# A change to a kernel

A Trainium2 kernel in raw Bass. Each change is traced through the code before it is run; then its result is given, and at the end why.

## The inputs

From the reference program:

~~~python
kernel_name = 'mk_xattn_seq_d2_seqx_r8_a2e3fc'
~~~

The reference program's inputs, by name, type and shape:

~~~text
x: float32 [4, 256, 256]
ctx_2048: float32 [4, 64, 256]
mask_Bx1xSxS2_ff0: float32 [4, 1, 256, 64]
L0_xattn_Wq: float32 [256, 256]
L0_xattn_bq: float32 [256]
L0_xattn_Wk: float32 [256, 64]
L0_xattn_bk: float32 [64]
L0_xattn_Wv: float32 [256, 64]
L0_xattn_bv: float32 [64]
L0_xattn_Wo: float32 [256, 256]
L0_xattn_bo: float32 [256]
L0_xattn_gamma: float32 [256]
L0_xattn_beta: float32 [256]
L1_xattn_ln1_scale: float32 [256]
L1_xattn_ln1_offset: float32 [256]
L1_xattn_wq1: float32 [256, 2048]
L1_xattn_bq1: float32 [2048]
L1_xattn_wk1: float32 [256, 2048]
L1_xattn_bk1: float32 [2048]
L1_xattn_wv1: float32 [256, 2048]
L1_xattn_bv1: float32 [2048]
L1_xattn_wo1: float32 [2048, 256]
L1_xattn_bo1: float32 [256]
L1_xattn_bias_k1: float32 [1, 1, 16, 128]
L1_xattn_bias_v1: float32 [1, 1, 16, 128]
L1_xattn_ln2_scale: float32 [256]
L1_xattn_ln2_offset: float32 [256]
L1_xattn_wq2: float32 [256, 2048]
L1_xattn_bq2: float32 [2048]
L1_xattn_wk2: float32 [256, 2048]
L1_xattn_bk2: float32 [2048]
L1_xattn_wv2: float32 [256, 2048]
L1_xattn_bv2: float32 [2048]
L1_xattn_wo2: float32 [2048, 256]
L1_xattn_bo2: float32 [256]
L1_xattn_bias_k2: float32 [1, 1, 16, 128]
L1_xattn_bias_v2: float32 [1, 1, 16, 128]
L1_xattn_ln_mlp_scale: float32 [256]
L1_xattn_ln_mlp_offset: float32 [256]
L1_xattn_w_fc1: float32 [256, 1024]
L1_xattn_b_fc1: float32 [1024]
L1_xattn_w_fc2: float32 [1024, 256]
L1_xattn_b_fc2: float32 [256]
~~~

## The kernel

This version passes the check below. Parts that the changes do not touch are left out, as marked.

~~~python
from contextlib import ExitStack
import concourse.bass as bass
from concourse import mybir
F32, F32R = mybir.dt.float32, mybir.dt.float32r
ALU = mybir.AluOpType
ACT = mybir.ActivationFunctionType
AX_X = mybir.AxisListType.X
P = 128
B, S, S2, D = 4, 256, 64, 256
DC = D // P
TILES = B * S // P
NH, KVH, HD = 32, 8, 8
# ... lines 13 to 16 left out
LAYERS, H, K = 2, 16, 128
# ... lines 18 to 22 left out
FC = F // P
HALF = 4
# ... lines 25 to 36 left out
BATCHES = ((0, 2), (0, HALF), (HALF, HALF))
BATCH_END = (2, 2 + HALF, 2 + 2 * HALF)
def build(nc, x_tok, xT_d, ctxT_d, mask_d, w0_d, cols0_d, rows_d, heads_d, bo_d, ln_d, fc1_d, bfc1_d, fc2_d,
          blockmask_d, ident_d, out_d):
    with ExitStack() as ctx:
# ... lines 42 to 55 left out
        X = sb("X", [P, TILES, D])
# ... lines 57 to 63 left out
        stats4, mv4 = sb("stats4", [P, HALF, 6]), sb("mv4", [P, HALF, 2])
        ve4, rstd4 = sb("ve4", [P, HALF]), sb("rstd4", [P, HALF])
# ... lines 66 to 85 left out
        z0 = sb("z0", [P, D])
        z1 = sb("z1", [P, D])
        ring = [sb(f"ring{w}", [P, W_N]) for w in range(SLOTS)]
        cols_hi = [sb(f"cols_hi{w}", [P, 4], F32R) for w in range(SLOTS)]
        cols_lo = [sb(f"cols_lo{w}", [P, 4], F32R) for w in range(SLOTS)]
        kTh = sb("kTh", [P, CK + 2], F32R)
        kTl = sb("kTl", [P, CK + 2], F32R)
        vTh = sb("vTh", [P, CK], F32R)
        bqh = sb("bqh", [P, P], F32R)
        vTl = over("vTl", [P, CK], "wk_rep")[:]
        bql = over("bql", [P, P], "wk_rep", CK)[:]
        ctxh = sb("ctxh", [P, DC, CK], F32R)
        ctxl = over("ctxl", [P, DC, CK], "ctxT")
        AC = sb("AC", [P, DC + 1, B, H, S2])
        ACb = sb("ACb", [P, DC + 1, H])
        VW = sb("VW", [P, B, HP, D])
        VWb = sb("VWb", [H + 1, D])
        ln_all = sb("ln_all", [P, (LAYERS + 1) * 4])
        xn = [sb(f"xn{i}", [P, D]) for i in range(HALF)]
        hT = [sb(f"hT{i}", [P, DC, P]) for i in range(2)]
        sx = sb("sx", [P, H, KEYS])
        pxm = sb("pxm", [P, 2, H * KEYS])
        px = pxm[:, 0, :].rearrange("p (h t) -> p h t", t=KEYS)
        pm = pxm[:, 1, 0:H * S2].rearrange("p (h t) -> p h t", t=S2)
        wh0 = [over(f"wh0_{w}", [P, W_COL], "pxm", w * H * KEYS) for w in range(2)]
        wh = [wh0 + wh0, [over(f"wh1_{w}", [P, W_COL], "scores_sb", w * W_COL) for w in range(SLOTS - 1)]
              + [over("wh1_3", [P, W_COL], "w0")]]
        wl = [over(f"wl{w}", [P, W_COL], f"ring{w}") for w in range(SLOTS)]
        pmb = sb("pmb", [P, H + 1])
        mx = sb("mx", [P, H])
        sm = sb("sm", [P, H])
        rs = sb("rs", [P, H])
        pT = pT0[:, 0:HP, :]
        pTb = sb("pTb", [H + 1, P])
        fc1 = sb("fc1", [P, DC, F])
        bfc1 = sb("bfc1", [P, FC])
# ... lines 122 to 127 stand in the diff
        gelu = over("gelu", [P, GELUS, HALF * P], "AC", FC * HALF * P, F32)
        s_banks = pb("s_banks", [P, 4, 512])
        bank4 = pb("bank4", [P, 512])
        bank5 = pb("bank5", [P, 512])
        bank6 = pb("bank6", [P, 512])
        bank7 = pb("bank7", [P, 512])
        s0_ps = s_banks[:, 0, :]
        pT0_ps = s_banks[:, 1, :]
        o0_ps = s_banks[:, 2, 0:NH * VO]
        oT0_ps = s_banks[:, 3, 0:D]
        wo0_ps = s_banks[:, 3, 256:256 + D]
        q0_ps = [s_banks[:, 3, c * S:(c + 1) * S] for c in range(DC)]
        first_hT_ps = [s_banks[:, 3, i * D:(i + 1) * D] for i in range(2)]
        kT_ps = [bank4[:, 0:CK], s_banks[:, 0, 0:CK]]
        vT_ps = [bank4[:, 256:256 + CK], s_banks[:, 3, 0:CK]]
        vwb_ps = [bank4[0:H, 0:D], bank6[0:H, 0:D]]
        vw_ps = bank5[:, :].rearrange("p (b d) -> p b d", b=2)
        ac_banks = [[bank6, bank7], [s_banks[:, 1, :], s_banks[:, 2, :], bank4]]
        def ac_ps(layer, w, j):
            return ac_banks[layer][(w + j) % 2 if layer == 0 else j][:, 0:CK + 2]
        sx_ps = s_banks[:, 0:2, :]
        sxb_ps = s_banks[:, 2, 0:H]
        pTb_ps = s_banks[0:H + 1, 3, 0:P]
# ... lines 151 to 157 stand in the diff
        ctx_in, w0_in, x_in, xt0_in, xt_in, mask_in, const_in, rows_in, mlp_in = (
            sem(n) for n in ("ctx_in", "w0_in", "x_in", "xt0_in", "xt_in", "mask_in", "const_in", "rows_in", "mlp_in"))
        out_done = sem("out_done")
        fills = sem("fills")
        wkrep_done = sem("wkrep_done")
        ln_stats, ln_mv, ln_eps, ln_rstd, ln_done = (
            sem(n) for n in ("ln_stats", "ln_mv", "ln_eps", "ln_rstd", "ln_done"))
        bqs_done, kT0_mm, kT0_out, v0_mm, v0_out, q0_mm, q0_out, kblk_done = (
            sem(n) for n in ("bqs_done", "kT0_mm", "kT0_out", "v0_mm", "v0_out", "q0_mm", "q0_out", "kblk_done"))
        s0_mm, sc0_done, mx0_done, sub0_done, exp0_done = (
            sem(n) for n in ("s0_mm", "sc0_done", "mx0_done", "sub0_done", "exp0_done"))
        pT0_mm, pT0_out, pv0_mm, rden0_done, o0_done, oT0_mm, oT0_out, wo0_mm, y0_done = (
            sem(n) for n in ("pT0_mm", "pT0_out", "pv0_mm", "rden0_done", "o0_done", "oT0_mm", "oT0_out",
                             "wo0_mm", "y0_done"))
        xbo_done, z1_done, x1_done = (sem(n) for n in ("xbo_done", "z1_done", "x1_done"))
        w_in = [sem(f"w_in{w}") for w in range(SLOTS)]
        bo_in = sem("bo_in")
        kT_mm, kT_out, vT_mm, vT_out, headcols, ac_mm, ac_out, bqk_out = (
            sem(n) for n in ("kT_mm", "kT_out", "vT_mm", "vT_out", "headcols", "ac_mm", "ac_out", "bqk_out"))
        kTh_out, vTh_out, w_hi, w_lo, w_lo_dve, ctx_hi, ctx_lo = (
            sem(n) for n in ("kTh_out", "vTh_out", "w_hi", "w_lo", "w_lo_dve", "ctx_hi", "ctx_lo"))
        vw_mm, vw_out_dve, vw_out_act, vwb_mm, vwb_out = (
            sem(n) for n in ("vw_mm", "vw_out_dve", "vw_out_act", "vwb_mm", "vwb_out"))
        vwb_zero = sem("vwb_zero")
        hT_mm, hT_out, s_mm, sx_done, mx_done, sub_done, exp_done, sm_done, rs_done, pm_done = (
            sem(n) for n in ("hT_mm", "hT_out", "s_mm", "sx_done", "mx_done", "sub_done", "exp_done", "sm_done",
                             "rs_done", "pm_done"))
        half_mm, half_sx, half_mx, half_sub, half_exp, half_sm, half_rs, half_pm = (
            sem(n) for n in ("half_mm", "half_sx", "half_mx", "half_sub", "half_exp", "half_sm", "half_rs", "half_pm"))
        pT_mm, pT_out, o_mm, x_done = (sem(n) for n in ("pT_mm", "pT_out", "o_mm", "x_done"))
        hTm_mm, hTm_out, g_mm, g_out, y_mm, y_done = (
            sem(n) for n in ("hTm_mm", "hTm_out", "g_mm", "g_out", "y_mm", "y_done"))
        xb2_done = sem("xb2_done")
        fc_hi, fc_lo, hTm_hi, hTm_lo, g_hi, g_lo = (
            sem(n) for n in ("fc_hi", "fc_lo", "hTm_hi", "hTm_lo", "g_hi", "g_lo"))
        m_stats, m_mv, m_eps, m_rstd, m_done = (sem(n) for n in ("m_stats", "m_mv", "m_eps", "m_rstd", "m_done"))
        def fc_quarter(q):
            if q < DC:
                return fc1l[:, q], fc1[:, q], fc1h[:, q]
            at = slice((q - DC) * FC // 2, (q - DC + 1) * FC // 2)
            return fc2l[:, at], fc2[:, at], fc2h[:, at]
        block = ctx.enter_context(nc.Block())
        ROUNDS = LAYERS * H // SLOTS
# ... lines 201 to 233 left out
        def _(pool):
# ... lines 235 to 267 left out
            def x_plus_bo(i):
                at = X[:, bass.ds(i, 1), :].rearrange("p a d -> p (a d)")
                pool.tensor_tensor(at, at, rows[:, 0:D], ALU.add).then_inc(xbo_done, 1)
            def gamma_beta(i):
                pool.wait_ge(ln_done, i + 1)
                pool.tensor_tensor(z1[:], z0[:], rows[:, D:2 * D], ALU.mult).then_inc(z1_done, 1)
                pool.wait_ge(z1_done, i + 1)
                pool.tensor_tensor(pool_carrier[:], ones[:, 0:1], ones[:, 0:1], ALU.mult)
                pool.tensor_tensor(X[:, bass.ds(i, 1), :].rearrange("p a d -> p (a d)"), z1[:], rows[:, 2 * D:3 * D],
                                   ALU.add).then_inc(x1_done, 1)
            def low_parts(h, w, layer=0):
                pool.wait_ge(w_hi, 2 * h + 2)
                n = W_COL if layer == 0 else W_POOL
                pool.tensor_tensor(wl[w][:, 0:n], ring[w][:, 0:n], wh[layer][w][:, 0:n].bitcast(F32), ALU.subtract)\
                    .then_inc(w_lo, 1)
                pool.tensor_tensor(cols_lo[w][:], ring[w][:, W_COL:W_N], cols_hi[w][:].bitcast(F32),
                                   ALU.subtract).then_inc(w_lo, 1)
# ... lines 285 to 315 left out
            for c in range(DC):
                pool.wait_ge(ctx_hi, c + 1)
                pool.wait_ge(v0_mm, 1)
                pool.tensor_tensor(ctxl[:, c], ctxT[:, c], ctxh[:, c].bitcast(F32), ALU.subtract).then_inc(ctx_lo, 1)
            pool.wait_ge(const_in, 32)
            pool.wait_ge(kT0_out, DC)
            pair0(0, first=True)
            with pool.Fori(1, B - 1) as b:
                pair0(b)
            pair0(B - 1, last=True)
            rstd_of(TILES - 1, eps0[:])
            gamma_beta(TILES - 1)
            with pool.Fori(2, TILES + 1) as n:
                rstd_of(ln_of1(n), eps1[:])
            low_parts(H, 0, 1)
            head_columns(H, 0)
            rstd_of(ln_of1(TILES + 1), eps1[:])
            low_parts(H + 1, 1, 1)
            with pool.Fori(SLOTS, LAYERS * SLOTS - 1) as r:
                for w in range(SLOTS):
                    head_columns(r * SLOTS + w + 1, (w + 1) % SLOTS)
                    low_parts(r * SLOTS + w + 2, (w + 2) % SLOTS, 1)
            for w in range(1, SLOTS):
                head_columns(LAYERS * H - SLOTS + w, w)
                if w + 1 < SLOTS:
                    low_parts(LAYERS * H - SLOTS + w + 1, w + 1, 1)
            for n in range(TILES + 2, TILES + 6):
                rstd_of(ln_of1(n), eps1[:])
                q = n - TILES - 2
                pool.wait_ge(fc_hi, q + 1)
                low, w, high = fc_quarter(q)
                pool.tensor_tensor(low, w, high.bitcast(F32), ALU.subtract).then_inc(fc_lo, 1)
            for n in range(TILES + 6, LAYERS * TILES):
                rstd_of(ln_of1(n), eps1[:])
# ... lines 350 to 356 stand in the diff
            for half in range(TILES // HALF):
                batch_rstd(half + 1)
                for i in range(half * HALF, (half + 1) * HALF):
                    hTm_low(i)
                pool.wait_ge(m_done, BATCH_END[half + 1])
                for i in range(half * HALF, (half + 1) * HALF):
                    x_plus_b2(i)
        @block.scalar
        def _(act):
            act.dma_start(cols0[:], cols0_d).then_inc(const_in, 16)
            act.dma_start(blockmask[:], blockmask_d).then_inc(const_in, 16)
            act.dma_start(xT[:, :, 0:S], xT_d[:, :, 0:S]).then_inc(xt0_in, 16)
            for c in range(DC):
                act.wait_ge(ctx_in, 16)
                nc.scalar.copy(ctxh[:, c], ctxT[:, c]).then_inc(ctx_hi, 1)
            act.wait_ge(const_in, 32)
            nc.scalar.mul(bq_s[:], cols0[:, 0:DC], SCALE0).then_inc(bqs_done, 1)
            for c in range(DC):
                act.wait_ge(kT0_mm, c + 1)
                nc.scalar.activation(kT0[:, c], s_banks[:, c, 0:CK], ACT.Identity,
                                     bias=cols0[:, DC + c:DC + c + 1]).then_inc(kT0_out, 1)
            def q_out(b):
                if some(b):
                    act.wait_ge(s0_mm, 2 * QUARTERS * b)
                act.wait_ge(q0_mm, DC * b + DC)
                for c in range(DC):
                    nc.scalar.activation(qT0[:, c], q0_ps[c], ACT.Identity, bias=bq_s[:, c:c + 1],
                                         scale=SCALE0).then_inc(q0_out, 1)
            def exp0(i, p):
                act.wait_ge(sub0_done, i + 1)
                nc.scalar.activation(sc0[p], sc0[p], ACT.Exp).then_inc(exp0_done, 1)
            def pT0_copy(i, g):
# ... lines 389 to 391 left out
                nc.scalar.copy(pT0[:, 4 * g:4 * g + 4], pT0_ps.rearrange("p (j t) -> p j t", j=4))\
                    .then_inc(pT0_out, 1)
            def oT0_copy(i):
                act.wait_ge(oT0_mm, i + 1)
                nc.scalar.copy(oT0[:], oT0_ps.rearrange("p (c t) -> p c t", c=DC)).then_inc(oT0_out, 1)
            def high_parts(h, w, layer=0):
# ... lines 398 to 400 left out
                nc.scalar.copy(wh[layer][w][:], ring[w][:, 0:W_COL]).then_inc(w_hi, 1)
                nc.scalar.copy(cols_hi[w][:], ring[w][:, W_COL:W_N]).then_inc(w_hi, 1)
# ... lines 403 to 414 left out
            def bqk_copy(h, hh, w, layer=0):
                act.wait_ge(ac_mm, 3 * h + DC + 1)
                ps = ac_ps(layer, w, DC)
                nc.scalar.copy(AC[:, DC, :, hh, :].rearrange("p b a t -> p b (a t)"),
                               ps[:, 0:CK].rearrange("p (b t) -> p b t", b=B)).then_inc(bqk_out, 1)
                nc.scalar.copy(ACb[:, DC, hh], ps[:, CK:CK + 1]).then_inc(bqk_out, 1)
            def vw_odd(h, hp, w):
                act.wait_ge(vw_mm, h + 1)
                rows_to = slice(S2 * (w % 2), S2 * (w % 2) + S2)
                nc.scalar.copy(VW[rows_to, 1::2, hp, :], vw_ps[S2:P]).then_inc(vw_out_act, 1)
            def hT_out_of(ps, n, p, layer):
                at = 4 * layer
                for c in range(DC):
                    nc.scalar.activation(hT[p][:, c], ps[:, c * P:(c + 1) * P], ACT.Identity,
                                         bias=ln_all[:, at + DC + c:at + DC + c + 1],
                                         scale=ln_all[:, at + c:at + c + 1]).then_inc(hT_out, 1)
# ... lines 431 to 464 left out
            high_parts(0, 0)
            q_out(0)
            kT_copy(0, 0)
            exp0(0, 0)
            tile0(0, 0, first=True)
            tile0(0, 1, first=True)
            with act.Fori(1, B - 1) as b:
                tile0(b, 0)
                tile0(b, 1)
            tile0(B - 1, 0, last=True)
            tile0(B - 1, 1, last=True)
            def hT_copies(n, p, layer):
                act.wait_ge(hT_mm, n + 1)
                act.wait_ge(s_mm, n - 1)
                hT_out_of(hT_ps, n, p, layer)
            def exp1(n):
                act.wait_ge(sub_done, n + 1)
                nc.scalar.activation(px[:], sx[:], ACT.Exp, scale=SCALE1).then_inc(exp_done, 1)
            def pT_copies(n):
                for g in range(2):
                    act.wait_ge(pT_mm, 3 * n + g + 1)
                    if g == 0 and some(n):
                        act.wait_ge(o_mm, n)
                    nc.scalar.copy(pT[:, 4 * g:4 * g + 4], pT_ps[g][:, :].rearrange("p (j t) -> p j t", j=4))\
                        .then_inc(pT_out, 1)
                act.wait_ge(pT_mm, 3 * n + 3)
                nc.scalar.copy(pTb[:], pTb_ps).then_inc(pT_out, 1)
            def hTm_copies(i):
                act.wait_ge(hTm_mm, i + 2)
                at = 4 * LAYERS
                for t in range(i, i + 2):
# ... lines 496 to 506 stand in the diff
                nc.scalar.copy(high, w).then_inc(fc_hi, 1)
            def attention(layer):
                def pair(n, first=False, last=False):
                    for p in range(2):
                        if last and p == 0 and layer + 1 < LAYERS:
                            high_parts((layer + 1) * H, 0, layer + 1)
                        if last and p == 1 and layer + 1 < LAYERS:
                            kT_copy((layer + 1) * H, 0, layer + 1)
                            high_parts((layer + 1) * H + 1, 1, layer + 1)
                        if first and p == 0:
                            act.wait_ge(half_sub, layer + 1)
                            nc.scalar.activation(px[:, 0:HP], sx[:, 0:HP], ACT.Exp, scale=SCALE1).then_inc(half_exp, 1)
                            act.wait_ge(sub_done, n + 1)
# ... lines 520 to 525 stand in the diff
                            if first and layer + 1 == LAYERS:
                                fc_high(2 * p)
                                fc_high(2 * p + 1)
# ... lines 529 to 535 stand in the diff
                    oT0_copy(TILES - 1)
                vw_odd((layer + 1) * H - 1, HP - 1, SLOTS - 1)
                pair(n0, first=True)
                with act.Fori(1, B - 1) as b:
                    pair(b * 2 + n0)
                pair(n0 + TILES - 2, last=True)
            attention(0)
            def round1(r, last=False):
                for w in range(SLOTS):
                    h, at = r * SLOTS + w, (r - SLOTS) * SLOTS + w
                    if not (last and w >= SLOTS - 2):
                        high_parts(h + 2, (w + 2) % SLOTS, 1)
                    bqk_copy(h, bass.ds(at, 1), w, 1)
                    if not (last and w == SLOTS - 1):
                        kT_copy(h + 1, (w + 1) % SLOTS, 1)
                        vw_odd(h, (r - SLOTS) * 2 + w // 2, w)
                        vT_copy(h + 1, (w + 1) % SLOTS, 1)
            vT_copy(H, 0, 1)
            with act.Fori(SLOTS, LAYERS * SLOTS - 1) as r:
                round1(r)
            round1(LAYERS * SLOTS - 1, last=True)
# ... lines 557 to 564 stand in the diff
                        act.wait_ge(g_lo, k - GELUS + 1)
                    nc.scalar.activation(gelu[:, k % GELUS], g_ps[f % 2], ACT.Gelu, bias=bfc1[:, f:f + 1])\
                        .then_inc(g_out, 1)
        @block.vector
        def _(dve):
            dve.wait_ge(w0_in, 16)
            for c in range(DC):
                nc.vector.tensor_copy(
                    wk_rep[:, c].rearrange("p (k g d) -> p k g d", k=KVH, g=G),
                    w0[:, c, D:D + KVH * HD].rearrange("p (k d) -> p k d", k=KVH).unsqueeze(2)
                    .to_broadcast([P, KVH, G, HD])).then_inc(wkrep_done, 1)
            dve.wait_ge(const_in, 32)
            for c in range(DC):
                dve.wait_ge(kT0_out, c + 1)
                nc.vector.tensor_tensor(
                    kblk[:, c], kT0[:, c, 0:S2].unsqueeze(1).to_broadcast([P, NHC, S2]),
                    blockmask[:, :].unsqueeze(2).to_broadcast([P, NHC, S2]), ALU.mult).then_inc(kblk_done, 1)
            def tile_of(i):
                return X[:, bass.ds(i, 1), :].rearrange("p a d -> p (a d)")
            def ln_moments(x, n):
                if some(n):
                    dve.wait_ge(ln_done, n)
                nc.vector.bn_stats(stats[:], x).then_inc(ln_stats, 1)
                dve.wait_ge(ln_stats, n + 1)
                nc.vector.tensor_copy(carrier[:], stats[:, 0:1])
                nc.vector.bn_aggr(mv[:], stats[:]).then_inc(ln_mv, 1)
            def ln_normal(out, x, n):
                dve.wait_ge(ln_rstd, n + 1)
                nc.vector.tensor_scalar(out, x, mv[:, 0:1], rstd[:], ALU.subtract, ALU.mult).then_inc(ln_done, 1)
            def batch_moments(k):
                first, n = BATCHES[k]
                done = BATCH_END[k] - n
                if k:
                    dve.wait_ge(m_mv, done)
                for j in range(n):
                    nc.vector.bn_stats(stats4[:, j, :], tile_of(first + j)).then_inc(m_stats, 1)
                if k:
                    dve.wait_ge(m_done, done)
                for j in range(n):
                    dve.wait_ge(m_stats, done + j + 1)
                    nc.vector.bn_aggr(mv4[:, j, :], stats4[:, j, :]).then_inc(m_mv, 1)
            def batch_normal(k):
                first, n = BATCHES[k]
                dve.wait_ge(m_rstd, k + 1)
                for j in range(n):
                    if k == 1:
                        dve.wait_ge(hT_mm, LAYERS * TILES)
                    elif k == 2:
                        dve.wait_ge(hTm_mm, j + 1)
                    nc.vector.tensor_scalar(xn[j][:], tile_of(first + j), mv4[:, j, 0:1], rstd4[:, j:j + 1],
                                            ALU.subtract, ALU.mult).then_inc(m_done, 1)
# ... lines 616 to 628 left out
            def sub0(i, p):
                dve.wait_ge(mx0_done, i + 1)
                nc.vector.tensor_tensor(
                    sc0[p].rearrange("p (h t) -> p h t", t=S2), sc0[p].rearrange("p (h t) -> p h t", t=S2),
                    mx0[:].unsqueeze(2).to_broadcast([P, NH, S2]), ALU.subtract).then_inc(sub0_done, 1)
# ... lines 634 to 649 left out
            def normal0(i):
                if some(i):
                    dve.wait_ge(z1_done, i)
                ln_normal(z0[:], y0[:], i)
# ... lines 654 to 659 left out
            def kT_low(h, w, layer=0):
                dve.wait_ge(kTh_out, h + 1)
                nc.vector.scalar_tensor_tensor(kTl[:, 0:CK], kT_ps[layer], ring[w][:, W_COL:W_COL + 1],
                                               kTh[:, 0:CK].bitcast(F32), ALU.add, ALU.subtract).then_inc(kT_out, 1)
            def vT_low(h, w, layer=0):
                dve.wait_ge(vTh_out, h + 1)
                nc.vector.scalar_tensor_tensor(vTl, vT_ps[layer], ring[w][:, W_COL + 3:W_COL + 4],
                                               vTh[:].bitcast(F32), ALU.add, ALU.subtract).then_inc(vT_out, 1)
            def low_parts(h, w):
                dve.wait_ge(w_hi, 2 * h + 1)
                nc.vector.tensor_tensor(wl[w][:, W_POOL:], ring[w][:, W_POOL:W_COL],
                                        wh[1][w][:, W_POOL:].bitcast(F32), ALU.subtract).then_inc(w_lo_dve, 1)
# ... lines 672 to 681 left out
            def tile0(b, p, first=False, last=False):
# ... lines 683 to 692 left out
                if not next_tile:
                    dve.wait_ge(x1_done, 2)
                    batch_moments(0)
# ... lines 696 to 710 left out
                if not next_tile:
                    batch_normal(0)
# ... lines 713 to 733 left out
            v_ps = s_banks[:, 2, 0:B * KVH * HD].rearrange("p (b k d) -> p b k d", b=B, k=KVH)
            bv = rows[:, 4 * D:].rearrange("p (k d) -> p k d", k=KVH).unsqueeze(1).to_broadcast([P, B, KVH, HD])
            for half in range(2):
                part = slice(S2 * half, S2 * half + S2)
                nc.vector.tensor_tensor(vblk[part, :, :, VO * half:VO * half + HD], v_ps[part], bv[part], ALU.add)\
# ... lines 739 to 746 left out
            def scores_out(n, b):
                dve.wait_ge(s_mm, n + 1)
                nc.vector.tensor_tensor(
                    sx[:, :, 0:S2], sx_ps.rearrange("p r (j t) -> p (r j) t", t=S2),
                    AC[:, DC, bass.ds(b, 1)].rearrange("p a h t -> p (a h) t"), ALU.add).then_inc(sx_done, 1)
                nc.vector.tensor_tensor(sx[:, :, S2:KEYS], sxb_ps.unsqueeze(2), ACb[:, DC, :].unsqueeze(2), ALU.add)\
                    .then_inc(sx_done, 1)
                dve.wait_ge(sx_done, 2 * n + 2)
                nc.vector.tensor_reduce(mx[:], sx[:], AX_X, ALU.max).then_inc(mx_done, 1)
                dve.wait_ge(mx_done, n + 1)
                nc.vector.tensor_tensor(sx[:], sx[:], mx[:].unsqueeze(2).to_broadcast([P, H, KEYS]), ALU.subtract)\
# ... lines 758 to 771 left out
            def first_tile(layer, between):
                n = layer * TILES
                h0, h1 = slice(0, HP), slice(HP, H)
                def add_bqk(h, half, done):
                    nc.vector.tensor_tensor(sx[:, h, 0:S2], sx_ps[:, half].rearrange("p (j t) -> p j t", t=S2),
# ... lines 777 to 779 left out
                def subtract(h, done):
                    nc.vector.tensor_tensor(sx[:, h, :], sx[:, h, :], mx[:, h].unsqueeze(2).to_broadcast([P, HP, KEYS]),
                                            ALU.subtract).then_inc(done, 1)
# ... lines 783 to 791 left out
                nc.vector.tensor_tensor(sx[:, :, S2:KEYS], sxb_ps.unsqueeze(2), ACb[:, DC, :].unsqueeze(2), ALU.add)\
                    .then_inc(sx_done, 1)
                add_bqk(h0, 0, half_sx)
                dve.wait_ge(sx_done, 2 * n + 1)
# ... lines 796 to 798 left out
                add_bqk(h1, 1, sx_done)
                dve.wait_ge(half_mx, layer + 1)
                subtract(h0, half_sub)
                dve.wait_ge(sx_done, 2 * n + 2)
                maximum(h1, mx_done)
                dve.wait_ge(mx_done, n + 1)
                subtract(h1, sub_done)
                between()
                dve.wait_ge(half_exp, layer + 1)
                total(h0, half_sm)
                dve.wait_ge(half_sm, layer + 1)
                nc.vector.reciprocal(rs[:, h0], sm[:, h0]).then_inc(half_rs, 1)
                if some(n):
                    dve.wait_ge(pT_mm, 3 * n)
                dve.wait_ge(half_rs, layer + 1)
                divide(h0, half_pm)
                dve.wait_ge(exp_done, n + 1)
                total(h1, sm_done)
                dve.wait_ge(sm_done, n + 1)
                nc.vector.reciprocal(rs[:, h1], sm[:, h1]).then_inc(rs_done, 1)
                dve.wait_ge(rs_done, n + 1)
                divide(h1, pm_done)
            def x_add(n, i):
                dve.wait_ge(o_mm, n + 1)
                nc.vector.tensor_tensor(tile_of(i), tile_of(i), o_ps, ALU.add).then_inc(x_done, 1)
            def attention(layer):
                n0 = layer * TILES
                heads = layer * H + H
                def pair(b, first=False, last=False):
                    for p in range(2):
                        i = 2 * b + p
                        n = n0 + i
                        mlp = last and layer + 1 == LAYERS
                        ahead = p if last else i + 2
                        if first and p == 0:
                            def last_head():
                                if layer == 0:
                                    vwb_add(heads - 1, layer)
                                vw_even(heads - 1, HP - 1, SLOTS - 1)
                            first_tile(layer, last_head)
                            if layer == 0:
# ... lines 840 to 850 stand in the diff
                            kT_low(heads, 0, layer + 1)
                        if not (first and p == 0):
                            sums(n)
                        if not mlp:
                            dve.wait_ge(hT_mm, n + 1)
                            ln_normal(xn[p][:], tile_of(ahead), ln_of1(n + 2))
                        if not (first and p == 0):
                            weights(n)
                        if last and p == 1 and not mlp:
                            low_parts(heads, 0)
                            low_parts(heads + 1, 1)
                            for j in range(DC):
# ... lines 863 to 870 stand in the diff
                pair(B - 1, last=True)
                if layer + 1 < LAYERS:
                    x_add(n0 + TILES - 1, TILES - 1)
            attention(0)
            dve.wait_ge(x_done, TILES)
            nc.vector.memset(VWb[0:H, :], 0.0).then_inc(vwb_zero, 1)
            dve.wait_ge(vwb_zero, 1)
            def round1(r, last=False):
                for w in range(SLOTS):
                    h, at = r * SLOTS + w, (r - SLOTS) * SLOTS + w
                    if not (last and w >= SLOTS - 2):
                        low_parts(h + 2, (w + 2) % SLOTS)
                    if not (last and w == SLOTS - 1):
                        kT_low(h + 1, (w + 1) % SLOTS, 1)
                    vwb_add(h, 1)
                    if not (last and w == SLOTS - 1):
                        vw_even(h, (r - SLOTS) * 2 + w // 2, w)
                        ac_copy(h + 1, bass.ds(at + 1, 1), (w + 1) % SLOTS, 0, 1)
                        vT_low(h + 1, (w + 1) % SLOTS, 1)
                        ac_copy(h + 1, bass.ds(at + 1, 1), (w + 1) % SLOTS, 1, 1)
            vT_low(H, 0, 1)
            with dve.Fori(SLOTS, LAYERS * SLOTS - 1) as r:
                round1(r)
            round1(LAYERS * SLOTS - 1, last=True)
            attention(1)
            def gelu_parts(k):
                f = k % FC
                dve.wait_ge(g_out, k + 1)
                if k == FC:
                    dve.wait_ge(y_mm, HALF)
                nc.vector.tensor_copy(gTh[:, f], gelu[:, k % GELUS]).then_inc(g_hi, 1)
                dve.wait_ge(g_hi, k + 1)
                nc.vector.tensor_tensor(gTl[:, f], gelu[:, k % GELUS], gTh[:, f].bitcast(F32), ALU.subtract)\
# ... lines 904 to 910 left out
            x_add(LAYERS * TILES - 1, TILES - 1)
            dve.wait_ge(x_done, LAYERS * TILES)
            batch_moments(2)
            gelu_parts(2)
            batch_normal(2)
            for f in range(3, FC):
                gelu_parts(f)
            for i in range(HALF):
# ... lines 919 to 921 left out
            for i in range(HALF, TILES):
                y_out(i)
        @block.tensor
        def _(pe):
# ... lines 926 to 933 left out
            for _ in range(WARM_UPS):
                mm(bank7[:, 0:P], ones[:], ones[:])
# ... lines 936 to 938 left out
            for m in range(DC):
                for c in range(DC):
                    last = mm(s_banks[:, m, 0:CK], wk_rep[:, c, m * P:(m + 1) * P], ctxT[:, c], c, DC)
# ... lines 942 to 955 left out
            for b in range(B):
                for half in range(2):
                    for c in range(DC):
                        last = mm(s_banks[S2 * half:S2 * half + S2, 2, b * KVH * HD:(b + 1) * KVH * HD],
# ... lines 960 to 962 left out
            def s0(i, p, q):
# ... lines 964 to 970 left out
                c, half = q // 2, q % 2
                mm(s0_ps, qT0[:, c, p * P:(p + 1) * P],
                   kblk[:, c, half * QH:(half + 1) * QH, :].rearrange("p h t -> p (h t)")).then_inc(s0_mm, 1)
# ... lines 974 to 1008 left out
            def col(layer, w, at, n=P):
                return wh[layer][w][:, at:at + n], wl[w][:, at:at + n]
# ... lines 1011 to 1027 left out
            def ac(h, w, j, layer=0):
# ... lines 1029 to 1033 left out
                elif layer == 1:
                    pe.wait_ge(bqk_out, 2 * h)
                elif j == DC:
                    pe.wait_ge(ac_out, 4 * h + 2)
                elif some(h):
# ... lines 1039 to 1048 left out
            def vw(h, w, layer=0):
# ... lines 1050 to 1053 left out
                for pair_of in range(2):
                    at = slice(pair_of * P, (pair_of + 1) * P)
                    last = mm3(vw_ps[:, pair_of], (vTh[:, at], vTl[:, at]), col(layer, w, W_O, D),
# ... lines 1057 to 1127 left out
            def hT_turn_ahead(n, p):
                pe.wait_ge(hT_out, DC * n)
                hT_turn(hT_ps, n, p)
            def scores(n, p, b):
                pe.wait_ge(hT_out, DC * n + DC)
                if some(n):
                    pe.wait_ge(sx_done, 2 * n)
                for half in range(2):
                    for c in range(DC):
                        mm(sx_ps[:, half], hT[p][:, c],
                           AC[:, c, bass.ds(b, 1), half * HP:(half + 1) * HP, :].rearrange("p a h t -> p (a h t)"),
                           c, DC)
                for c in range(DC):
                    last = mm(sxb_ps, hT[p][:, c], ACb[:, c, :], c, DC)
                last.then_inc(s_mm, 1)
            def first_scores(layer):
                n = layer * TILES
                pe.wait_ge(hT_out, DC * n + DC)
                if some(n):
                    pe.wait_ge(sx_done, 2 * n)
                for c in range(DC):
                    mm(sxb_ps, hT[0][:, c], ACb[:, c, :], c, DC)
                for half in range(2):
                    for c in range(DC):
                        last = mm(sx_ps[:, half], hT[0][:, c],
                                  AC[:, c, 0, half * HP:(half + 1) * HP, :].rearrange("p h t -> p (h t)"), c, DC)
                    last.then_inc(s_mm if half else half_mm, 1)
            def weights_turn(n, first=False):
                if first:
                    pe.wait_ge(half_pm, n // TILES * 2 + 2)
                else:
                    pe.wait_ge(pm_done, 2 * n + 2)
                if some(n):
                    pe.wait_ge(pT_out, 3 * n)
                for g in range(2):
                    if first and g == 1:
                        pe.wait_ge(pm_done, 2 * n + 2)
                    for j in range(4):
                        hp = 4 * g + j
                        last = nc.tensor.transpose(pT_ps[g][:, j * P:(j + 1) * P],
                                                   pm[:, 2 * hp:2 * hp + 2, :].rearrange("p h t -> p (h t)"), ident[:])
                    last.then_inc(pT_mm, 1)
                if first:
                    pe.wait_ge(y0_done, TILES)
                nc.tensor.transpose(pTb_ps, pmb[:], ident[:]).then_inc(pT_mm, 1)
            def values(n, b, halfway=None):
                if some(n):
                    pe.wait_ge(x_done, n)
                for hp in range(HP):
                    if halfway and hp == HP // 2:
                        halfway()
                    if hp % 4 == 0:
                        pe.wait_ge(pT_out, 3 * n + hp // 4 + 1)
                    mm(o_ps, pT[:, hp], VW[:, bass.ds(b, 1), hp, :].rearrange("p a d -> p (a d)"), hp, HP + 1)
                pe.wait_ge(pT_out, 3 * n + 3)
                mm(o_ps, pTb[:], VWb[:], HP, HP + 1).then_inc(o_mm, 1)
# ... lines 1184 to 1197 stand in the diff
                if f == 0:
                    pe.wait_ge(fc_lo, 4)
                    pe.wait_ge(hTm_lo, (half + 1) * HALF)
                if half or f >= 2:
                    pe.wait_ge(g_out, half * FC + f - 1)
                for c in range(DC):
                    w, t = slice(f * P, (f + 1) * P), slice(half * HALF * P, (half + 1) * HALF * P)
                    last = mm3(g_ps[f % 2], (fc1h[:, c, w], fc1l[:, c, w]), (hTmh[:, c, t], hTml[:, c, t]), c, DC)
                last.then_inc(g_mm, 1)
            def attention(layer):
                n0 = layer * TILES
                heads = layer * H + H
                def pair(b, first=False, last=False):
                    n = n0 + 2 * b
# ... lines 1212 to 1217 stand in the diff
                                pe.wait_ge(vwb_out, heads)
                                pe.wait_ge(vw_out_dve, heads)
                                pe.wait_ge(vw_out_act, heads)
                                pe.wait_ge(bo_in, 16 * layer + 16)
                        elif not last:
                            scores(n + 2, 0, b + 1)
                        elif not mlp:
# ... lines 1225 to 1242 stand in the diff
                if layer == 0:
                    pe.wait_ge(o0_done, TILES)
                first_scores(layer)
                if layer == 0:
                    pe.wait_ge(hT_out, 2 * DC)
                    turn_o0(TILES - 1, 1, B)
                    vwb(heads - 1, SLOTS - 1, layer)
                vw(heads - 1, SLOTS - 1, layer)
                if layer == 0:
                    wo0(TILES - 1)
                pair(0, first=True)
                with pe.Fori(1, B - 1) as b:
                    pair(b)
                pair(B - 1, last=True)
            attention(0)
            def round1(r, last=False):
                for w in range(SLOTS):
                    h = r * SLOTS + w
                    ac(h, w, DC, 1)
                    if not (last and w == SLOTS - 1):
                        keys(h + 1, (w + 1) % SLOTS, 1)
                    pe.wait_ge(x_done, TILES)
                    vwb(h, w, 1)
                    if not (last and w == SLOTS - 1):
                        vw(h, w, 1)
                        vals(h + 1, (w + 1) % SLOTS, 1)
                        for j in range(DC):
                            ac(h + 1, (w + 1) % SLOTS, j, 1)
            vals(H, 0, 1)
            with pe.Fori(SLOTS, LAYERS * SLOTS - 1) as r:
                round1(r)
            round1(LAYERS * SLOTS - 1, last=True)
# ... lines 1275 to 1282 stand in the diff
                    if i >= 2:
                        pe.wait_ge(y_done, i - 1)
                    for f in range(FC):
                        if j == 0:
                            pe.wait_ge(g_lo, half * FC + f + 1)
                        t = slice(j * P, (j + 1) * P)
                        last = mm3(y_ps[i % 2], (gTh[:, f, t], gTl[:, f, t]), (fc2h[:, f], fc2l[:, f]), f, FC)
                    last.then_inc(y_mm, 1)
def kernel(**inputs):
    import numpy as np
    import concourse.bacc as _bacc
    from concourse.bass_utils import run_bass_kernel_spmd as _run
    a = {n: np.asarray(v) for n, v in inputs.items()}
    def columns(v):
        return v.reshape(-1, P).T
    def rows_by_chunk(w):
        return w.reshape(DC, P, -1).transpose(1, 0, 2)
    x, c = a["x"], a["ctx_2048"]
    p0, p1 = "L0_xattn_", "L1_xattn_"
    bk_rep = np.broadcast_to(a[p0 + "bk"].reshape(KVH, 1, HD), (KVH, G, HD)).reshape(-1)
    heads = np.zeros((LAYERS, H, P, W_N), np.float32)
    for i in range(LAYERS):
        def get(name):
            return a[f"{p1}{name}{i + 1}"]
        for at, name in ((W_K, "wk"), (W_V, "wv")):
            heads[i, :, :, at:at + D] = get(name).reshape(DC, P, H, K).transpose(2, 1, 0, 3).reshape(H, P, D)
        heads[i, :, :, W_QT:W_QT + D] = get("wq").reshape(D, H, K).transpose(1, 2, 0)
        heads[i, :, :, W_O:W_O + D] = get("wo").reshape(H, K, D)
        for h in range(H):
            heads[i, h, :, W_BV + h] = get("bias_v").reshape(H, K)[h]
        for j, name in enumerate(("bk", "bq", "bias_k", "bv")):
            heads[i, :, :, W_COL + j] = get(name).reshape(H, K)
# ... lines 1315 to 1317 left out
    arrays = {
# ... lines 1319 to 1325 left out
        "heads": heads.reshape(LAYERS * H, P, W_N),
        "bo": np.stack([a[f"{p1}bo{i + 1}"] for i in range(LAYERS)]),
# ... lines 1328 to 1346 left out
~~~

## The check

Each version is built for the chip and then run in the instruction-level simulator with its race detector on. The run must end, and the outputs must be finite and agree with the reference within bounds. A version can fail by a data race, a semaphore race, a deadlock, NaN or inf, wrong values, a read of memory that it has not written, or a refusal by the build. The simulator fills memory that was never written with NaN and refuses most reads of bytes that still belong to an earlier tile.

## Change 1, to the kernel above

~~~diff
--- before.py
+++ after.py
@@ -122,6 +122,7 @@
         fc2 = over("fc2", [P, FC, D], "kblk", 0, F32)
         fc1h, fc1l = over("fc1h", [P, DC, F], "ring0"), over("fc1l", [P, DC, F], "fc1")
         fc2h, fc2l = over("fc2h", [P, FC, D], "ring2"), over("fc2l", [P, FC, D], "kblk")
+        hTm = [z[:].rearrange("p (c t) -> p c t", c=DC) for z in (z0, z1)]
         hTmh, hTml = over("hTmh", [P, DC, B * S], "xT"), over("hTml", [P, DC, B * S], "mask")
         gTh, gTl = over("gTh", [P, FC, HALF * P], "scores_sb"), over("gTl", [P, FC, HALF * P], "AC")
         GELUS = 4
@@ -151,7 +152,7 @@
         pT_ps = [bank4, bank5]
         o_ps = bank6[:, 0:D]
         hT_ps = bank7[:, 0:D]
-        hTm_ps = [bank7[:, 0:D], bank7[:, D:2 * D], s_banks[:, 2, 0:D], s_banks[:, 2, D:2 * D]]
+        hTm_ps = [[bank7, bank7, bank7, s_banks[:, 2, :]][i // 2][:, i % 2 * D:(i % 2 + 1) * D] for i in range(TILES)]
         g_ps = [s_banks[:, 0, :], s_banks[:, 1, :]]
         y_ps = [bank4[:, 0:D], bank5[:, 0:D]]
         ident_in, bv_in, ln_in = (sem(n) for n in ("ident_in", "bv_in", "ln_in"))
@@ -350,7 +351,7 @@
             def hTm_low(i):
                 pool.wait_ge(hTm_hi, i + 1)
                 at = slice(i * P, (i + 1) * P)
-                pool.tensor_tensor(hTml[:, :, at], hT[i % 2][:], hTmh[:, :, at].bitcast(F32), ALU.subtract)\
+                pool.tensor_tensor(hTml[:, :, at], hTm[i % 2], hTmh[:, :, at].bitcast(F32), ALU.subtract)\
                     .then_inc(hTm_lo, 1)
             def x_plus_b2(i):
                 pool.tensor_tensor(X[:, i, :], X[:, i, :], rows[:, 3 * D:4 * D], ALU.add).then_inc(xb2_done, 1)
@@ -496,11 +497,11 @@
                     if t >= 2:
                         act.wait_ge(hTm_lo, t - 1)
                     for c in range(DC):
-                        nc.scalar.activation(hT[t % 2][:, c], hTm_ps[t % HALF][:, c * P:(c + 1) * P],
+                        nc.scalar.activation(hTm[t % 2][:, c], hTm_ps[t][:, c * P:(c + 1) * P],
                                              ACT.Identity, bias=ln_all[:, at + DC + c:at + DC + c + 1],
                                              scale=ln_all[:, at + c:at + c + 1]).then_inc(hTm_out, 1)
                     act.wait_ge(hTm_out, DC * (t + 1))
-                    nc.scalar.copy(hTmh[:, :, t * P:(t + 1) * P], hT[t % 2][:]).then_inc(hTm_hi, 1)
+                    nc.scalar.copy(hTmh[:, :, t * P:(t + 1) * P], hTm[t % 2]).then_inc(hTm_hi, 1)
             def fc_high(q):
                 act.wait_ge(mlp_in, 48)
                 low, w, high = fc_quarter(q)
@@ -520,6 +521,8 @@
                             nc.scalar.activation(px[:, HP:], sx[:, HP:], ACT.Exp, scale=SCALE1).then_inc(exp_done, 1)
                         else:
                             exp1(n + p)
+                        if last and p == 0 and layer + 1 == LAYERS:
+                            hTm_copies(0)
                         pT_copies(n + p)
                         if not last:
                             hT_copies(n + p + 2, p, layer)
@@ -529,7 +532,6 @@
                         elif layer + 1 < LAYERS:
                             hT_copies(n + p + 2, p, layer + 1)
                         elif p == 0:
-                            hTm_copies(0)
                             hTm_copies(2)
                 n0 = layer * TILES
                 if layer == 0:
@@ -557,8 +559,8 @@
             attention(1)
             for half in range(TILES // HALF):
                 for f in range(FC):
-                    if half == 0 and f in (4, 6):
-                        hTm_copies(f)
+                    if half == 0 and f >= 6:
+                        hTm_copies(2 * f - 8)
                     k = half * FC + f
                     act.wait_ge(g_mm, k + 1)
                     if k >= GELUS:
@@ -840,11 +842,13 @@
                                 residual0(TILES - 1)
                                 normal0(TILES - 1)
                         else:
+                            if mlp and p == 0:
+                                batch_moments(1)
                             scores_out(n, b)
                         if layer == 0 and first and p == 1:
                             dve.wait_ge(x1_done, TILES)
                         if mlp and p == 0:
-                            batch_moments(1)
+                            batch_normal(1)
                         if not mlp:
                             ln_moments(tile_of(ahead), ln_of1(n + 2))
                         if last and p == 1 and not mlp:
@@ -863,8 +867,6 @@
                                 ac_copy(heads, slice(0, 1), 0, j, layer + 1)
                         if not (first and p == 0):
                             x_add(n - 1, i - 1)
-                        if mlp and p == 0:
-                            batch_normal(1)
                 pair(0, first=True)
                 with dve.Fori(1, B - 1) as b:
                     pair(b)
@@ -1184,14 +1186,14 @@
             def hTm_turn(i):
                 if i == 0:
                     pe.wait_ge(hT_out, LAYERS * TILES * DC)
-                elif i == 2:
+                elif i < 6:
+                    pe.wait_ge(hTm_out, DC * i)
+                else:
                     pe.wait_ge(sx_done, 2 * LAYERS * TILES)
-                else:
-                    pe.wait_ge(hTm_out, DC * (i - 2))
                 for t in range(i, i + 2):
                     pe.wait_ge(m_done, BATCH_END[0] + t + 1)
                     for c in range(DC):
-                        last = nc.tensor.transpose(hTm_ps[t % HALF][:, c * P:(c + 1) * P],
+                        last = nc.tensor.transpose(hTm_ps[t][:, c * P:(c + 1) * P],
                                                    xn[t % HALF][:, c * P:(c + 1) * P], ident[:])
                     last.then_inc(hTm_mm, 1)
             def fc1_product(half, f):
@@ -1212,6 +1214,8 @@
                     mlp = last and layer + 1 == LAYERS
                     for p in range(2):
                         if p == 0:
+                            if mlp:
+                                hTm_turn(0)
                             scores(n + 1, 1, b)
                             if first:
                                 pe.wait_ge(bqk_out, 2 * heads)
@@ -1225,18 +1229,19 @@
                             for j in range(DC):
                                 ac(heads, 0, j, layer + 1)
                         weights_turn(n + p, first and p == 0)
-                        if not mlp:
+                        late = first and p == 0
+                        if not mlp and not late:
                             hT_turn_ahead(n + p + 2, p)
                         if last and p == 0 and not mlp:
                             pe.wait_ge(sx_done, 2 * n + 4)
                             keys(heads, 0, layer + 1)
                         if mlp and p == 0:
-                            hTm_turn(0)
-                            values(n + p, b, halfway=lambda: hTm_turn(2))
+                            hTm_turn(2)
+                            values(n + p, b)
                             for f in range(2):
                                 fc1_product(0, f)
                         else:
-                            values(n + p, b)
+                            values(n + p, b, halfway=(lambda: hT_turn_ahead(n + 2, 0)) if late else None)
                 pe.wait_ge(ac_out, 4 * heads)
                 pe.wait_ge(vwb_out, heads - 1)
                 pe.wait_ge(vT_out, heads)
@@ -1275,8 +1280,8 @@
             attention(1)
             for half in range(TILES // HALF):
                 for f in range(0 if half else 2, FC):
-                    if half == 0 and f in (4, 6):
-                        hTm_turn(f)
+                    if half == 0 and f >= 6:
+                        hTm_turn(2 * f - 8)
                     fc1_product(half, f)
                 for j in range(HALF):
                     i = half * HALF + j
~~~

### Trace

1. Hunks in order.
- New list `hTm`: views of `z0` and `z1` as [P, DC, P].
- `hTm_ps`: tiles 0-5 in bank7 (columns by parity), tiles 6 and 7 in `s_banks[:, 2]`; before, tiles 2 and 3 were there.
- Pool `hTm_low` reads `hTm[i % 2]` instead of `hT`.
- ACT `hTm_copies` writes and reads `hTm`, PSUM index `t`.
- ACT pair: `hTm_copies(0)` moves between `exp1(14)` and `pT_copies(14)`; `hTm_copies(2)` stays after.
- ACT MLP loop: copies of 4 and 6 move from f = 4, 6 to f = 6, 7.
- DVE: `batch_moments(1)` moves before `scores_out(14)`, `batch_normal(1)` right after it, no longer after `x_add`.
- PE `hTm_turn`: i = 2 and 4 wait on `hTm_out`; the wait `sx_done >= 2 * LAYERS * TILES` moves from i = 2 to i = 6.
- PE pair: `hTm_turn(0)` before `scores(15)`; `hTm_turn(2)` before `values(14)` instead of halfway; the first tile's `hT_turn_ahead` goes halfway into `values`.
- PE MLP loop: turns 4 and 6 at f = 6, 7.

2. Who still uses `z0` and `z1`? They are [P, 256] F32, so the view is DC x 128. Layer 0's `normal0` writes z0 and Pool `gamma_beta` writes z1; the last use is the read before `x1_done` reaches TILES. DVE waits `x1_done, TILES` in layer 0's first pair, and all of layer 1 hangs on later DVE results. ACT's first write of `hTm[0]` waits `hTm_mm >= 2`, which follows `m_done >= 4` from DVE. Ordered. Both are written by the activation before the copy reads them, with `hTm_out >= DC * (t + 1)` between.

3. Reuse of `hTm`: t = 2 writes z0 after `hTm_lo >= 1`. Pool's low part 0 waited `hTm_hi >= 1`, so both readers are finished. The same holds for t = 7 with `hTm_lo >= 6`.

4. bank7. `hTm_turn(0)` waits `hT_out >= 32`, so the copy of tile 15 out of `hT_ps` has finished. ACT waits `hTm_mm >= 2` and so reads only after both transposes. `hTm_turn(2)` waits `hTm_out >= 4` and `hTm_turn(4)` waits `hTm_out >= 8`: all reads of the previous pair are over. Tiles 6 and 7 go to bank 2 of `s_banks` after `sx_done >= 32`, past the last read of `sxb_ps`. No bank is shared at one time here.

5. DVE `batch_moments(1)` reads X tiles 0-3 at n = 14, before the wait `s_mm >= 15`. Is `x_add(11, 3)` complete, given that same-engine order on VectorE does not make a read-after-write safe? At n = 13 DVE ran `x_add(12, 4)`, which waited `o_mm >= 13`. `values(12)` increments it after `pe.wait_ge(x_done, 12)`. So x_done was 12 and tile 3 had landed. The buffer waits `m_mv >= 2` and `m_done >= 2` are those of batch 0.

6. Can the early `hTm_turn(0)` deadlock? PE waits `m_done >= 3` and `4`. DVE needs `s_mm >= 15` (from `scores(14)`, issued in pair b = 2), `m_rstd >= 2` from Pool, and `hT_mm >= 16` from `hT_turn_ahead(15)`, also in pair b = 2. Pool comes to `batch_rstd(1)` after `rstd_of` for n = 15, whose moments are in pair b = 2. No cycle. ACT's early `hTm_copies(0)` needs only `hTm_mm >= 2`. PE `hTm_turn(2)` needs `hTm_out >= 4`, which ACT gives before its `pT_copies(14)`. No cycle.

7. First tile: `hT_turn_ahead(2, 0)` in the middle of `values(0)`. It waits `hT_out >= 4` and, in the turn, on DVE's normalization, which comes before DVE's first `x_add`. bank7 is not bank6, so the open group in `o_ps` is untouched. ACT's `hT_copies(2)` follows `pT_copies(0)`, which does not need the turn. For layer 1, n = 8, the same. Closes, apart from the body of `hT_turn`, which is left out.

8. MLP loop: `2 * f - 8` gives 4 and 6 at f = 6 and 7 on both PE and ACT; F is left out, but FC = 8 makes these the last two trips. PE at f = 6 waits `m_done >= 7`; DVE's `batch_normal(2)` follows `gelu_parts(2)`, which needs g_out 3, supplied by then. `batch_normal(2)` writes `xn[j]` after `hTm_mm >= j + 1`. No cycle.

9. The moved `sx_done` wait. Which accesses did it protect besides bank 2? `g_ps = [s_banks[:, 0, :], s_banks[:, 1, :]]` and `sx_ps = s_banks[:, 0:2, :]` are the same two banks. In the last pair of layer 1, PE issues: `hTm_turn(0)`, `scores(15)` into `sx_ps`, `weights_turn(14)`, `hTm_turn(2)`, `values(14)`, then `fc1_product(0, 0)` and `fc1_product(0, 1)` into banks 0 and 1. DVE must read `sx_ps` for tile 15 in `scores_out(15)` before those products write. Previously `hTm_turn(2)` inside `values(14)` waited `sx_done >= 32`, both increments of `scores_out(15)`.

10. Does any remaining wait imply that read? PE's waits after `scores(15)`, one by one:
- `scores(15)` itself waits `sx_done >= 30`: tile 14 only.
- `weights_turn(14)`: `pm_done >= 30`, `pT_out >= 42`: tile 14's weights, earlier in the DVE stream.
- `hTm_turn(2)`: `hTm_out >= 4`, `m_done >= 5, 6`: from `batch_normal(1)`, before DVE's sums(14).
- `values(14)`: `x_done >= 14`, which is `x_add(13)`, the last DVE work of n = 14; `pT_out >= 43..45`, which ACT gives from `pT_mm`.
- `fc1_product(0, 0)`: `fc_lo >= 4` and `hTm_lo >= 4`. The latter goes through Pool's `hTm_low(3)`, ACT's `hTm_copies(2)`, and `hTm_mm >= 4`. ACT reaches that before `exp1(15)`, so it has not waited for `sub_done >= 16`.
- `fc1_product(0, 1)` has no wait, since `if half or f >= 2` is false.
None comes from `scores_out(15)`, which DVE issues after `x_add(13)`.

11. So the VectorE read of banks 0 and 1 for tile 15 and the TensorE writes of `g_ps` are unordered. The Trainium skill's PSUM page says a TensorE write and a VectorE read on one bank and quadrant must be kept apart by semaphores. The DVE read may often finish first, since PE has `values(14)` and the low-part chain to pass, so values may come out right; the ordering is still missing on every schedule.

12. Weighing. Deadlock was tested in steps 6 to 8 and not found; the reused `z0`/`z1`, bank7 and the earlier moments are ordered. The fault left is the lost `sx_done >= 32` before the first two fc1 products. It should be reported as a race between `scores_out(15)` reading `sx_ps` and the matmul of `fc1_product` into `g_ps`. The only doubt is whether the detector judges by ordering or by actual overlap in time.

Verdict before the run: it fails with a data race (chance of passing: 7 in 100).

### Result

The version failed with a data race.

~~~text
PsumBankConflict: PSUM bank conflict (core 0): PE WRITE(s_banks) and the earlier DVE READ(s_banks) both use PSUM bank 0, partitions 0-31, and nothing orders them: the earlier instruction is DVE instruction #606 and engine PE is only synchronized with DVE instructions through #605.
Prior Instruction I-3040 : DVE TensorTensor wait:S[s_mm]>=16 out=[dt.float32@sx_set:[[1040, 128], [65, 16], [1, 64]]] in=[dt.float32@s_banks_set:[[2048, 128], [1, 1024]], dt.float32@AC_set+11264:[[12288, 128], [1, 1024]]] op=AluOpType.add  update:S[sx_done]++1
Current Instruction I-5399 :  PE Matmult wait:S[hTm_lo]>=4 out=[dt.float32@s_banks_set:[[2048, 128], [1, 512]]] in=[dt.float32r@hTmh_67_set:[[2048, 128], [1, 512]], dt.float32r@fc1h_63_set:[[2048, 128], [1, 128]]] start_tensor_calc=True stop_tensor_calc=False tile_size=(128, 128) tile_position=(0, 0) 
~~~

## Trying a fix

Steps 9 to 11 found this fault: DVE #606, waiting `s_mm>=16`, is the `sx_ps` read of `scores_out(15)`; the PE matmul waiting `hTm_lo>=4` is `fc1_product(0, 0)`. A repair must supply `sx_done >= 32` before both early products, leaving the earlier turns unblocked.

~~~diff
--- before.py
+++ after.py
@@ -1239,4 +1239,5 @@
                             hTm_turn(2)
                             values(n + p, b)
+                            pe.wait_ge(sx_done, 2 * LAYERS * TILES)
                             for f in range(2):
                                 fc1_product(0, f)
~~~

The count 32 includes both increments of `scores_out(15)`, so banks 0 and 1 are read before either product writes them. DVE reaches that read from `s_mm >= 16` and `x_add(13)`, both supplied by PE work before the new wait, so no cycle appears. The wait at turn 6 remains and is harmless. The main risk is a second fault hidden behind the first, in `hTm` reuse, the late turns or left-out lines; the printed waits cover those seen. Chance of passing: 89 in 100.

The patched version passed the check.

The run confirms that no reported conflict remains and that the early wait does not deadlock. The patched version was not run on a chip. The patch cures the fault: both products now follow `scores_out(15)`. It gives up only their freedom to start before the reads of `scores_out(15)`, and keeps every hunk of the change. The "must" before the run was too strong for banks 0 and 1: the read of `sx_ps` gives the first of the two increments, so `sx_done >= 31` would already order it, and the second increment stands for the read of `sxb_ps` in bank 2. The wait left in `hTm_turn(6)` is now redundant. The head of `fc1_product(0, 0)` would serve equally. No hunk was tested alone.

## Why change 1 failed

The rule is on the Trainium skill's PSUM page: a TensorE write and a VectorE read of one bank and quadrant must be separated by a semaphore. Before the change, `hTm_turn(2)` supplied this halfway through `values(14)` by waiting `sx_done` >= 2 * 2 * 8 = 32.

A run on a chip can go wrong when the two meet: by that page a collision raises an error and gives wrong data, and an early matmul would overwrite unread scores. Chip behaviour: not run.

The trace in hindsight. Steps 9 and 10 decided it and hold: they name the lost wait and eliminate PE's other waits. One item of step 10 is mislabelled: `pT_out >= 42` is 3 * 14 and counts the copies of tiles 0 to 13, so only `pm_done >= 30` belongs to tile 14's weights; neither comes from `scores_out(15)`, so the conclusion stands. Step 1 is incomplete where it says that tiles 2 and 3 were in `s_banks[:, 2]` before: by `t % HALF`, tiles 6 and 7 were there too. Step 12's doubt, "whether the detector judges by ordering or by actual overlap in time", is settled: the text says "nothing orders them" and calls the DVE read the earlier instruction. The message names only bank 0; the like hazard of `fc1_product(0, 1)` on bank 1 follows from the code. The pass of the patched version also supports steps 2 to 8, whose accesses it keeps. Step 7 rested on the left-out body of `hT_turn`, and step 8 on FC = 8 with F left out.

To carry over. When a wait moves to a later call because one buffer behind it was re-banked, list every other bank that the old wait covered for later instructions on that engine, here `g_ps` over `sx_ps`, and check that each still has an ordering before its first write.
